# A change to a kernel

A Trainium2 kernel in Tile. Each change is traced through the code before it is run; then its result is given, and at the end why.

## The inputs

From the reference program:

~~~python
kernel_name = 'mk_adj_preln_d4_adj_256_99dc60'
~~~

The reference program's inputs, by name, type and shape:

~~~text
x: float32 [4096, 256]
adj: int32 [4096, 4096]
L0_gnn_positions: float32 [4096, 3]
L0_gnn_curv_feats: float32 [4096, 6]
L0_gnn_W: float32 [256, 256]
L0_gnn_a_l: float32 [8, 32]
L0_gnn_a_r: float32 [8, 32]
L0_gnn_Wc: float32 [8, 6]
L0_gnn_gate: float32 []
L1_gnn_W: float32 [256, 256]
L1_gnn_b_W: float32 [256]
L1_gnn_a_vec: float32 [512]
L1_gnn_b_a: float32 [1]
L2_gnn_W: float32 [256, 256]
L2_gnn_a: float32 [512, 1]
L2_gnn_wtrans: float32 [512, 256]
L3_gnn_W: float32 [4, 64, 256]
L3_gnn_b: float32 [4, 64]
~~~

## The kernel

This version passes the check below. Parts that the changes do not touch are left out, as marked.

~~~python
import math
from contextlib import ExitStack
import concourse.bass as bass
import concourse.tile as tile
from concourse import mybir
from concourse.masks import make_identity
from concourse._compat import with_exitstack
F32 = mybir.dt.float32
BF16 = mybir.dt.bfloat16
I32 = mybir.dt.int32
U32 = mybir.dt.uint32
FP16 = mybir.dt.float16
# ... lines 13 to 628 left out
):
# ... lines 630 to 800 left out
    ) as ps_o:
# ... lines 802 to 877 left out
        to = keep.tile([P, 1], F32, name="to")
# ... lines 879 to 1246 left out
                to_col, to_col, 1.0 / FRACTION, last_col, op0=OP.mult, op1=OP.min
            )
            nc.vector.tensor_scalar(nbr[:, t, :], to_col, -1.0, 0.0, op0=OP.add, op1=OP.max)
        def begin0(t):
            of0[t]["x"] = fetch(work, tile_rows(x_in, t), [P, C], "x", bufs=4)
            of0[t]["g"] = gather_early(t, table0, ROW0, g_pool)
        def begin0_late(t):
            gather_late(t, of0[t]["g"], table0, ROW0)
        def before0(t):
            ps = ps_b.tile([P, 3, 512], F32, name="pb")
            my = mine0[:, t % MINE, :]
            nc.any.tensor_copy(
                my[:, P:].rearrange("p (i v) -> p i v", i=3), upper(own0[:, t, :, :])
            )
            s_ps, parts = spread(ps, of0[t].pop("st"), my, P + 3 * V0)
            s = of0[t]["s"] = work.tile([P, EC, P], F32, name="s_f", bufs=3)
            nc.scalar.copy(three(s), s_ps)
            mine = of0[t]["mine"] = work.tile([P, EC + 1, V0], F32, name="mine")
            nc.vector.tensor_reduce(
                three(mine[:, :EC, :]), parts.rearrange("p b c (i v) -> p b c v i", i=3), AX.X, OP.add
            )
            nc.gpsimd.tensor_scalar(
                mine[:, SELF, :H0], own0[:, t, 0, :H0], noloop[:, t : t + 1], None, op0=OP.add
            )
        def score0(t):
            g, mine = of0[t]["g"], of0[t].pop("mine")
            d = of0[t]["d"] = work.tile([P, EC, CF], F32, name="d")
            nc.vector.tensor_sub(d, g[:, :EC, C + H0 :], mine[:, :EC, H0:])
            e = of0[t]["e"] = work.tile([P, EC + 1, H0], F32, name="e")
            nc.vector.tensor_add(e, g[:, :, C : C + H0], mine[:, :, :H0])
            nc.vector.scalar_tensor_tensor(e, e, 0.2, e, op0=OP.mult, op1=OP.max)
        def turn_d(t):
            pd = bank(ps_t, "pt")[: EC * CF, :P]
            nc.tensor.transpose(pd, of0[t].pop("d").rearrange("p c f -> p (c f)"), ident)
            d_t = of0[t]["d_t"] = work.tile([EC * CF, P], F32, name="d_t")
            nc.scalar.activation(d_t, pd, AF.Abs)
        def curve(t):
            of0[t]["b"] = bank(ps_t, "pt")
            pc = of0[t]["b"][:, : EC * H0]
            nc.tensor.matmul(
                pc, lhsT=of0[t].pop("d_t"), rhs=wc_b.rearrange("p c h -> p (c h)"), start=True, stop=True
            )
        def weigh0(t):
            g, e, b = of0[t]["g"], of0[t].pop("e"), of0[t].pop("b")
            K = EC + 1
            pc = b[:, : EC * H0].rearrange("p (c h) -> p c h", h=H0)
            nc.vector.tensor_add(e[:, :EC, :], e[:, :EC, :], pc)
            w = b[:, 128 : 128 + K * H0].rearrange("p (k h) -> p k h", h=H0)
            nc.scalar.activation(w, e, AF.Exp)
            nc.scalar.activation(g[:, :, C : C + H0], e, AF.Exp)
            gh = heads(g[:, :, :C], H0)
            nc.vector.tensor_mul(gh, gh, w[:, :, :, None].to_broadcast([P, K, H0, D0]))
        def attend0(t):
            g, s_f = of0[t].pop("g"), of0[t].pop("s")
            o = of0[t]["o"] = bank(ps_o, "o")[:, : C + H0]
            summed(o, s_f, g, C + H0, [(ident, g[:, SELF, : C + H0])])
        def finish0(t):
            o, x = of0[t].pop("o"), of0[t].pop("x")
            nc.vector.reciprocal(inv[0][:, t, :], o[:, C:])
            y = work.tile([P, H0, D0], F32, name="y")
            nc.vector.tensor_mul(
                y, o[:, :C].rearrange("p (h d) -> p h d", h=H0),
                inv[0][:, t, :, None].to_broadcast([P, H0, D0]),
            )
            nc.vector.tensor_add(x, x, y.rearrange("p h d -> p (h d)"))
            of0[t]["r"], of0[t]["rstd"] = normed(work, x)
            store(tile_rows(xs[0], t), x)
        def turn1(t):
            of0[t]["hT"] = transposed(work, ps_t, of0[t].pop("r"))
        def rows1(t):
            rstd = of0[t].pop("rstd")
            pp = times(ps_t, of0[t].pop("hT"), wcat1, C + 2)
            row = rows12[t // 2 % len(rows12)][:, t % 2, :]
            nc.scalar.activation(row[:, 1:], pp[:, : C + 1], AF.Copy, scale=rstd)
            nc.scalar.activation(own[0][:, t, 0:1], pp[:, C + 1 :], AF.Identity, bias=cst, scale=rstd)
            if t % 2:
                store_two(table1, t, rows12[t // 2 % len(rows12)])
            if t % 4 == 3:
                split_own(own[0], t, 4)
        plan = []
        def put(when, f, *a):
            plan.append((when, len(plan), f, a))
        per_r = NB // PB
        T_PIECE, T_LATER, FIRST = 2.5, 2.875, 16
        T_ROWS, T_TILE, AHEAD = 2.3, 11.5, 40
        def at_piece(i):
            return 8 + T_PIECE * min(i, FIRST) + T_LATER * max(i - FIRST, 0)
        put(0, constants)
        put(9, lambda: through(wcat0[:, :, C:], w0_s, lambda k: am[:, k, :]))
        put(20, constants_of_lists)
        put(70, later_weights)
        for r in range(NR):
            for k in range(per_r):
                put(at_piece(r * per_r + k), piece, r, k)
                put(at_piece(r * per_r + k) + 2.5, pack, r, k)
        for t in range(NT):
            put(7 + t // 4 * 4 * T_ROWS, norm0, t)
            put(13 + t * T_ROWS, turn0, t)
            put(15.5 + t * T_ROWS, rows0, t)
        groups = [(q, GT) for q in range(0, NT, GT)]
        found = {}
        for q, n in groups:
            for t in range(q, q + n):
                last = at_piece((t // (RG // P) + 1) * per_r - 1) + 7 + 2.5 * (t % (RG // P))
                put(last, rank, t)
            put(last + 1, columns, q, n)
            put(last + 19, places, q, n)
            for t in range(q, q + n):
                found[t] = last + 23
        first = 17 + NE // P * T_ROWS
        begun = {}
        for t in range(NT):
            begun[t] = max(found[t] + 8, begun[t - 1] + T_TILE if t else first)
            when = max(found[t] + 1.5 * (t % 4), begun[t] - AHEAD)
# ... lines 1361 to 1367 stand in the diff
            put(w - 9 + 0, score0, t)
            put(w - 5, turn_d, t)
            put(w + 2, curve, t)
            put(w + 3, weigh0, t)
            put(w + 15, attend0, t)
            put(w + 20, finish0, t)
            put(w + 24.6, turn1, t)
            put(w + 27, rows1, t)
        put(found[NT - 1] + 20, fits)
        for _, _, f, a in sorted(plan, key=lambda p: p[:2]):
            f(*a)
        bad_1 = const.tile([P, 1], F32, name="bad_1")
        nc.vector.tensor_reduce(bad_1, bad, AX.X, OP.add)
    with tc.tile_pool(name="work", bufs=2) as work, tc.tile_pool(name="kept", bufs=1) as kept:
        total_s = kept.tile([P, C + K3], F32, name="total_s")
        w3_s = kept.tile([P, KC, C], F32, name="w3_s")
        nc.scalar.dma_start(w3_s, w3_t.rearrange("(k p) f -> p k f", p=P))
        wt_s = kept.tile([P, 2 * KC, C], F32, name="wt_s")
        nc.scalar.dma_start(wt_s, wtrans.rearrange("(k p) f -> p k f", p=P))
        b3_s = kept.tile([P, C], F32, name="b3_s")
        nc.scalar.dma_start(b3_s, bcast_rows(b3, P, C))
        a2_of = kept.tile([P, NT, EC + 1], F32, name="a2_of")
        mine1 = kept.tile([P, MINE, P + 3], BF16, name="mine1")
        nc.gpsimd.tensor_copy(mine1[:, :, :P], ident_b[:, None, :].to_broadcast([P, MINE, P]))
        def by_edge(pool, t, st, own_t):
            my = mine1[:, t % MINE, :]
            nc.any.tensor_copy(my[:, P:], upper(own_t))
            s, parts = spread(pool.tile([P, 3, 512], F32, name="s_ps"), st, my, P + 3)
            a = work.tile([P, EC + 1], F32, name="a", bufs=3)
            nc.vector.tensor_reduce(a[:, :EC].rearrange("p (b c) -> p b c", c=3), parts, AX.X, OP.add)
            return s, a
        XT = min(NT, 4)
        def rows_of_x(a, t):
            return a[t * P : (t + XT) * P, :].rearrange("(i p) c -> p i c", p=P)
        HC = HE // P
        S2 = LATE - HC
        def weights():
            return work.tile([P, 2 * (HC + 2) * P], F32, name="sw")
        late_rows = kept.tile([P, LB, 3, ROW1], BF16, name="late_rows")
        col_late = kept.tile([P, NT], F32, name="col_late")
        late_no = kept.tile([P, LB], F32, name="late_no")
        def in_parts(parts, row, rest):
            nc.scalar.copy(parts[0], row)
            nc.vector.tensor_sub(rest, row, parts[0])
            nc.scalar.copy(parts[1], rest)
            nc.vector.tensor_sub(parts[2], rest, parts[1])
        def keep_late(rows, width):
            for b in range(0, LB, 2):
                n = min(LB, b + 2) - b
                row = rows[b // 2 - (LB + 1) // 2][:, 2 - n :, :]
                rest = work.tile([P, 2, ROW1], F32, name="rest", bufs=1)[:, :n, :width]
                in_parts([late_rows[:, b : b + n, i, :width] for i in range(3)], row, rest)
        def go_to(t, to):
            pm = bank(ps_e, "pe")[:, :P]
            nc.tensor.matmul(
                pm, lhsT=col_late[:, t : t + 1].to_broadcast([P, P]), rhs=ident, start=True, stop=True
            )
            nc.vector.tensor_tensor(
                to.rearrange("p (b e) -> p b e", b=LB), pm[:, None, :].to_broadcast([P, LB, P]),
                late_no[:, :, None].to_broadcast([P, LB, P]), op=OP.is_equal,
            )
        def expanded(t, of, width, pool, name):
            to = of.pop("to")
            ps = bank(pool, name)[:, :width]
            for b in range(LB):
                for i in range(3):
                    nc.tensor.matmul(
                        ps, lhsT=to[:, b * P : (b + 1) * P], rhs=late_rows[:, b, i, :width],
                        start=(b == 0 and i == 0), stop=(b == LB - 1 and i == 2),
                    )
            nc.scalar.copy(of["g"][:, LATE, :width], ps)
        def store_x(dst, t, of):
            if t % XT == XT - 1:
                store(rows_of_x(dst, t + 1 - XT), of.pop("all_x"))
        def by_slot(a):
            return a.rearrange("p (c r) -> p c r", r=P)
        def run(table, width, x_of, steps, first=None, expand=False, rows=True):
            of, late = [{} for _ in range(NT)], {}
            def loads(t):
                two = t // 2 * 2
# ... lines 1448 to 1874 left out
~~~

## The check

Each version is built for the chip and then run in the instruction-level simulator with its race detector on. The run must end, and the outputs must be finite and agree with the reference within bounds. A version can fail by a data race, a semaphore race, a deadlock, NaN or inf, wrong values, a read of memory that it has not written, or a refusal by the build. The simulator fills memory that was never written with NaN and refuses most reads of bytes that still belong to an earlier tile. Tile gives a tile its slot at its first write; tiles of one tag take their slots in the order in which the code first writes them, while other ready work may be reordered; a deadlock over slots is found when the kernel is built. The race detector takes semaphore waits and drains, with what follows from them, as order. Queue order serves between TensorE's matmuls and transposes, except in the row-tile case below; on another engine it does not order a compute instruction's write after an earlier compute instruction's read, whatever the distance. It also counts as data races, when nothing orders them, two engines on one PSUM bank and 32-partition quadrant, reads included; two matmuls from different row tiles of one tiling mode into one bank and quadrant; and two Pool instructions in which different Q7 cores both read or both write the same 16 partitions, the cores being counted from each operand's start partition. A wait on an engine's compute instruction covers its earlier compute instructions. Most reads of SBUF or PSUM bytes last written under another tensor's name are refused, padding included.

## Change 1, to the kernel above

~~~diff
--- before.py
+++ after.py
@@ -1361,7 +1361,7 @@
             put(when, mark, t)
             put(when + 4, find_edges, t)
         for t in range(NT):
-            w = begun[t] + 22
+            w = begun[t] + 18
             put(begun[t], begin0, t)
             put(max(begun[t] + 0.1, begun[0] + 12), begin0_late, t)
             put(w - 10, before0, t)
~~~

### Trace

1. One hunk. `w = begun[t] + 22` becomes `w = begun[t] + 18`. The value `w` is a sort key in `plan` for `before0` (w-10), `score0` (w-9), `turn_d` (w-5), `curve` (w+2), `weigh0` (w+3), `attend0` (w+15), `finish0` (w+20), `turn1` (w+24.6) and `rows1` (w+27). `begin0` (begun[t]) and `begin0_late` keep their keys. No shape, tag, bank count or index is edited; only the order in which Python emits the calls can change.

2. Order within one tile t. Old keys relative to begun[t]: begin0 0, late 0.1, before0 12, score0 13, turn_d 17, curve 24, weigh0 25, attend0 37, finish0 42, turn1 46.6, rows1 49. New: 0, 0.1, 8, 9, 13, 20, 21, 33, 38, 42.6, 45. Does `score0` still follow `begin0_late`? For later tiles 0.1 < 9. For t = 0, late sits at begun[0]+12: `max(begun[t] + 0.1, begun[0] + 12)`. Old score0(0) was at 13, after 12. New score0(0) is at begun[0]+9, before begin0_late(0) at begun[0]+12. This is an inversion.

3. What does that inversion do? `score0` takes `g` from `of0[t]["g"]`, which `begin0` sets through `gather_early(t, table0, ROW0, g_pool)`. The Python name exists, so no KeyError. It then reads `g[:, :EC, C + H0 :]` and `g[:, :, C : C + H0]`, the latter over all EC+1 slots. `gather_late(t, of0[t]["g"], table0, ROW0)` receives the same g tile and the table, so by its arguments it fills the remaining part of g. Its body is left out. Its name and signature say that early covers some edge columns and late covers others; the split is not printed, although `LATE` occurs later as a column index in `of["g"][:, LATE, :width]`.

4. Could `gather_late` write only columns that score0 does not read? The slots are EC edges plus SELF, and score0's second add reads every slot's C..C+H0. Any column gathered late carries a full row of ROW0, including these scores. Then for t=0 the `tensor_add(e, g[:, :, C : C + H0], ...)` is emitted before the DMA that fills them. Tile tracks dependencies in program order, so it makes the later DMA wait on the read instead of the reverse. Those bytes were then never written for tile 0, or hold an earlier tile's data.

5. Does another tile share the inversion? With T_TILE = 11.5, begun[1] is at least begun[0]+11.5; late(1) is at max(begun[1]+0.1, begun[0]+12), no later than begun[1]+0.5, before score0(1) at begun[1]+9. Middle and last tiles have late at +0.1. Only tile 0 is affected.

6. `before0(0)` at +8: it needs `st` from of0[0] and reads `own0`, `noloop`. `find_edges` is keyed `when + 4` with `when = max(found[t] + 1.5 * (t % 4), begun[t] - AHEAD)`. As begun[t] >= found[t]+8, t=0 gives find_edges at most begun[0]-4 when found decides, well before +8. For t%4=3, when <= found+4.5 and find_edges <= found+8.5 <= begun+0.5. That order stands.

7. Are the slot orders across tiles disturbed? Relative distances between all the `w` stages are unchanged; only those against stages whose keys do not use `w`, such as begin0, gathers, norm0, rank and places, shift by 4. Tag `pt` is written and soon read by its own stages: curve at w+2 to weigh0 at w+3, with turn_d and turn1 of other tiles between as before. x with bufs=4: the span from begin0 to finish0 shrinks from 42 to 38, thus fewer live tiles at once. This lowers slot pressure. The interleaving with `norm0` and `places` uses pools in left-out lines.

8. What would first fail for tile 0? The DVE add in `score0` reads g bytes of the late columns. On the printed lines `g_pool` is used from `begin0(0)` first, so the slot may be fresh, and the Trainium skill does not say more about its contents. The read of unwritten bytes is refused or delivers NaN fill. A tile write by `gather_early` gives the slot, so the remaining bytes carry no write under this tile's name. The unseen possibility is that a left-out line pre-fills g; then stale values would give wrong results.

9. Weighing: the key inversion at t=0, begun[0]+9 against begun[0]+12, is definite on the printed lines. A read before the write is met at `score0(0)` on every schedule. Finite wrong values would need a pre-fill that is not printed; a pass would need gather_late to be empty or redundant. The forecast is a read of memory not yet written.

Verdict before the run: it reads memory that it has not written, or goes out of bounds (chance of passing: 6 in 100).

### Result

The version read memory that it had not written, or went out of bounds.

~~~text
RuntimeError: Attempt to read data for sbuf tensor g_1470 (id: 372) accessed memory that's partially uninitialized
~~~

## Trying a fix

Steps 2 and 4 found this: g_1470 in SBUF is a `g` that `score0` reads partially uninitialized, key begun[0] + 9 against begun[0] + 12 for `begin0_late`. The repair holds back only tile 0's `score0`; the late gather's own floor may guard table rows and stays.

~~~diff
--- before.py
+++ after.py
@@ -1366,5 +1366,5 @@
             put(max(begun[t] + 0.1, begun[0] + 12), begin0_late, t)
             put(w - 10, before0, t)
-            put(w - 9 + 0, score0, t)
+            put(max(w - 9, begun[0] + 12.5), score0, t)
             put(w - 5, turn_d, t)
             put(w + 2, curve, t)
~~~

For tile 0 the keys become 8 for `before0`, 12 for `begin0_late`, 12.5 for `score0` and 13 for `turn_d`, so every slot of `g` is written before its read and `d` exists before it is turned. Later tiles keep w - 9, since begun[1] is at least 11.5 later. `mine` for tile 1 comes only at 19.5. The remaining risk is a slot order in left-out lines that the shift of 4 upsets; it looks small. Chance of passing: 87 in 100.

The patched version passed the check.

The pass confirms that the failing read was tile 0's early `score0`; not run on a chip. The patch cures the order: `score0(0)` follows `begin0_late(0)`. It gives up 3.5 of the 4 units gained for that one call; later tiles keep `w - 9`. The message does not name the reading instruction; that it was in `score0(0)` follows from the pass of a patch that moves only that call. The forecast's "every slot of `g`" rested on gather bodies that are left out. Whether the floor of `begin0_late` "may guard table rows" stays untested.

## Why change 1 failed

The rule that decides the case is the check's: a DVE read of SBUF bytes never written is refused. Tile takes dependencies in the order in which the code emits the calls, so a late gather emitted after the read waits for it instead of feeding it.

Before the change, the offset of 22 protected tile 0: `score0(0)` stood at begun[0] + 13, one unit behind the late gather's floor. A chip would likely be harmed too (not run): the scores of tile 0 that read the unwritten part of `g` would come from whatever SBUF held.

The trace in hindsight. Step 2 decided it. Its keys recount correctly, as do step 5's limit to tile 0, step 6's `find_edges` bounds and step 7's span of 42 to 38.

Step 7 is false in "with turn_d and turn1 of other tiles between": at the minimum spacing of 11.5, the nearest are turn1(t-2) at w+1.6 and turn_d(t+1) at w+6.5, neither between w+2 and w+3. Its "fewer live tiles at once" does not hold for the peak either: at that spacing 42 and 38 both lie between 34.5 and 46, so four `x` tiles overlap before and after the edit.

Step 4's split of the slots and step 8's fresh slot rested on left-out lines. Step 8 names "The DVE add"; `tensor_sub` reads `g` first, and the message names neither. The result settles the doubt about a pre-fill: part of the tile was unwritten. The patched version, which moves only `score0(0)`, passed, so no second fault lay behind the first in this check.

To carry over. When an edit shifts the keys of a sorted emission plan, compare the consumers with any producer whose key has its own floor, such as `begun[0] + 12`, for every tile in which that floor decides the key, because the usual per-tile offset does not hold there. Here the first tile was the one that broke.
